# A change to a kernel

A Trainium2 kernel in raw Bass. Each change is traced through the code before it is run; then its result is given, and at the end why.

## The inputs

From the reference program:

~~~python
kernel_name = 'mk_gps_d1_gnn_r32_4b149e'
~~~

The reference program's inputs, by name, type and shape:

~~~text
x: float32 [3125, 256]
src: int32 [53125]
dst: int32 [53125]
edge_type_400: int32 [53125]
L0_gnn_rel1: float32 [400, 256]
L0_gnn_W_in1: float32 [256, 256]
L0_gnn_W_out1: float32 [256, 256]
L0_gnn_W_loop1: float32 [256, 256]
L0_gnn_b1: float32 [256]
L0_gnn_rel2: float32 [400, 256]
L0_gnn_W_in2: float32 [256, 256]
L0_gnn_W_out2: float32 [256, 256]
L0_gnn_W_loop2: float32 [256, 256]
L0_gnn_b2: float32 [256]
L0_gnn_res: float32 [1]
L0_gnn_mu_w: float32 [256, 256]
L0_gnn_mu_b: float32 [256]
L0_mix_Wq: float32 [4, 256, 256]
L0_mix_Wk: float32 [4, 256, 256]
L0_mix_Wv: float32 [4, 256, 256]
L0_mix_Wo: float32 [4, 256, 256]
L0_mix_bo: float32 [4, 256]
L0_mix_ln1_g: float32 [4, 256]
L0_mix_ln1_b: float32 [4, 256]
L0_mix_W1: float32 [4, 256, 1024]
L0_mix_b1: float32 [4, 1024]
L0_mix_W2: float32 [4, 1024, 256]
L0_mix_b2: float32 [4, 256]
L0_mix_ln2_g: float32 [4, 256]
L0_mix_ln2_b: float32 [4, 256]
L0_ffn_sW1: float32 [256, 256]
L0_ffn_sb1: float32 [256]
L0_ffn_sW2: float32 [256, 128]
L0_ffn_sb2: float32 [128]
L0_ffn_sW3: float32 [128, 256]
L0_ffn_sb3: float32 [256]
L0_ffn_eW1: float32 [4, 256, 128]
L0_ffn_eb1: float32 [4, 128]
L0_ffn_eW2: float32 [4, 128, 64]
L0_ffn_eb2: float32 [4, 64]
L0_ffn_eW3: float32 [4, 64, 256]
L0_ffn_eb3: float32 [4, 256]
L0_ffn_gW: float32 [256, 4]
L0_ffn_gb: float32 [4]
~~~

## The kernel

This version passes the check below. Parts that the changes do not touch are left out, as marked.

~~~python
from contextlib import ExitStack
import numpy as np
import concourse.bass as bass
from concourse import mybir
F32 = mybir.dt.float32
I32 = mybir.dt.int32
ALU = mybir.AluOpType
ACT = mybir.ActivationFunctionType
AX = mybir.AxisListType.X
ds = bass.ds
P = 128
D = 256
KC = D // P
T = 125
EP = P
GT = 5
HEADS, DH = 8, 32
# ... lines 18 to 21 left out
RING = 8
SLOTS = 4
# ... lines 24 to 32 stand in the diff
    E = io["src"].shape[0]
    L, _, FF = io["L0_mix_W1"].shape
    FC = FF // P
    NT = N // T
    NG = NT // GT
# ... lines 38 to 43 left out
    at_joint, at_group, steps = {}, {}, sum(STEPS_FRONT)
    for lay in range(L):
        at_joint[lay] = steps
# ... lines 47 to 53 left out
    RU, UW, BU = RING // UNIT, WIN // UNIT, BLOCK // UNIT
# ... lines 55 to 63 left out
    SCALE = float(DH) ** -0.25
# ... lines 65 to 69 left out
    KM = 8
# ... lines 71 to 77 left out
    with ExitStack() as ctx:
        def sb(name, shape, dt=F32):
            return ctx.enter_context(nc.sbuf_tensor(name, shape, dt))
        def sem(name):
            return ctx.enter_context(nc.semaphore(name))
        def bank(name):
            return ctx.enter_context(nc.psum_tensor(name, [P, 512], F32))
        ps_seg = [bank("ps_seg0"), bank("ps_seg1")]
        ps_hid = [bank("ps_hid0"), bank("ps_hid1")]
        ps_dn, ps_kv, ps_x1, ps_x2 = bank("ps_down"), bank("ps_kv"), bank("ps_x1"), bank("ps_x2")
        def halves(b):
            return [b[:, 0:D], b[:, D:2 * D]]
        ps_down, ps_b, (ps_turn_a, ps_q) = halves(ps_dn), halves(ps_x1), halves(ps_x2)
        ps_qT = [(ps_x2, 0), (ps_x2, 1), (ps_x1, 0), (ps_x1, 1), (ps_x2, 0)]
        ps_two, ps_turn = [ps_dn, ps_kv], [ps_x1, ps_x2]
        xres = sb("xres", [T, NT, D])
        qT_all = sb("qT_all", [P, NT, KC * T])
        accp = sb("acc", [P, 2 * NT, AW])
        acc = accp[0:T]
        wqkv = sb("wqkv", [P, KC, 3 * D])
        wo = sb("wo", [P, KC, D])
        wff = sb("wff", [P, 2 * KC * FF])
        w1 = wff[:, 0:KC * FF].rearrange("p (c f) -> p c f", c=KC)
        w2 = wff[:, KC * FF:].rearrange("p (f d) -> p f d", f=FC)
        ln1p = sb("ln1p", [P, 2, KC])
# ... lines 103 to 119 left out
        ones = sb("ones", [P, P])
        head_mask = sb("head_mask", [P, P])
        zeros = sb("zeros", [T, AW])
        xh = sb("xh", [T, GT, D])
        hT = sb("hT", [P, GT, KC, T])
        gT = sb("gT", [P, 2, FC, T])
        xha = sb("xha", [T, 2, D])
        hTa = sb("hTa", [P, 2, KC, T])
        kv5p = sb("kv5", [P, GT, 2 * KC, P + 1])
# ... lines 129 to 136 stand in the diff
        ctxacc = sb("ctxacc", [P, KC, P + 1])
        ctxm, ctxT = kdiag, sb("ctxT", [P, KC, P])
# ... lines 139 to 142 left out
        mv = sb("mv", [T, GT, 2])
        var = sb("var", [T, GT])
        seed = sb("seed", [T, GT], I32)
# ... lines 146 to 151 stand in the diff
        flat_s = qT_all[:, :, :].rearrange("p t n -> p (t n)")
        flat_r = rg[:, :, :].rearrange("p r d -> p (r d)")
# ... lines 154 to 190 left out
        part = sb("part", [T, 1])
# ... lines 192 to 251 left out
        s_xha = sem("front_xh_ready")
        s_tra = counted("front_xh_transposed", 2)
        s_hTa = counted("front_hT_ready", 1)
        s_kv = sem("kv_done")
        s_kve = counted("kv_copied", 1)
        s_q = counted("q_done", 2)
        s_qe = counted("q_copied", 1)
        s_km = sem("kmax_dve")
        s_kmT = sem("kmax_transposed")
        s_kdg = sem("kmax_diagonal")
        s_kmB = sem("kmax_spread")
        s_ks = sem("k_shifted")
        s_ke = sem("k_exp")
        s_kf = sem("context_fade_ready")
        s_ctx = counted("context_done", 1)
        s_cacc = counted("context_added", 1)
        s_qd = sem("q_dve")
        s_qs = sem("q_shifted")
        s_qx = sem("q_exp")
        s_qn = sem("q_normed")
        s_qtr = counted("q_transposed", 1)
        s_qTe = counted("qT_copied", 1)
# ... lines 274 to 278 left out
        s_ao = counted("attention_done", 1)
# ... lines 280 to 285 left out
        s_gel = counted("gelu_done", 2)
        s_fo = counted("ffn_done", 1)
        s_xf = counted("x_ffn_added", 1)
# ... lines 289 to 324 left out
        class Chain:
            def __init__(self, eng, s, base=0):
                self.eng, self.s, self.base, self.n = eng, s, base, 0
# ... lines 328 to 335 left out
        def inv_sqrt(dve, chain, variance, v, bits, y, t, between=lambda: None):
# ... lines 337 to 350 left out
        def norm_stats(dve, chain, rows, between=lambda: None):
# ... lines 352 to 374 left out
        def transpose_rows(pe, dst, rows):
            for c in range(KC):
                ins = pe.transpose(dst[:, c * T:(c + 1) * T], rows[:, c * P:(c + 1) * P], ident[0:T, 0:T])
            return ins
        def pair(j):
            return j // 2 * 2, min(j // 2 * 2 + 2, GT)
# ... lines 381 to 394 left out
        def is_last(gi):
            return gi == NG - 1
        def is_first(gi):
            return gi == 0
        def marks(lay, gi):
            n = STEPS_GROUP[lay][gi] // UNIT
            if lay < L - 1:
                at = dict(up0=2, up1=4, down0=5, up2=7, down1=8, up3=10, down2=11, up4=13, down3=14, ctx=15, end=16)
# ... lines 403 to 412 stand in the diff
        for name, cols in (("mu", KC * D), ("sW1", KC * D), ("sW2", KC * P), ("sW3", D), ("eW1", NX * KC * P),
                           ("eW2", NX * EH2), ("eW3", NX * D), ("gW", KC * NX)):
            offs[name] = (at, at + cols)
            at += cols
        assert at <= 2 * KC * FF
# ... lines 418 to 452 left out
        def load_w1(eng, lay):
            eng.dma_start(w1, rows_of(io["L0_mix_W1"][lay])).then_inc(s_w1, 16)
            eng.dma_start(b1p[:, :], columns(io["L0_mix_b1"][lay]),
                         allow_slow_non_contiguous=True).then_inc(s_w1, 16)
        def load_w2(eng, lay):
            eng.dma_start(w2, rows_of(io["L0_mix_W2"][lay])).then_inc(s_w2, 16)
# ... lines 459 to 463 left out
        def _(sp):
# ... lines 465 to 498 left out
            for m in range(GL):
                sp.dma_start(rel_d[:, m * D:(m + 1) * D], io[f"L0_gnn_rel{m + 1}"]).then_inc(s_rel, 16)
            load_qkv(sp, 0)
            sp.dma_start(res_b[:, :], io["L0_gnn_res"].partition_broadcast(T)).then_inc(s_par, 16)
            load_wo(sp, 0)
            load_ln2(sp, 0)
            load_b2(sp, 0)
# ... lines 506 to 513 stand in the diff
                        sp.wait_ge(s_edge[u], it * (2 * 16 * UNIT) + 2 * 16 * UNIT)
                    sp.dma_start(rel2_d[ds(it * (RING // BLOCK) + h, 1)].rearrange("o p (s d) -> p (o s) d", d=D),
                                 rg[:, h * BLOCK:(h + 1) * BLOCK, D:]).then_inc(s_r2st[h], 16)
            sp.wait_ge(s_tr, DENSE_LAYER * NT + (DENSE_GROUP + 2) * GT)
            dense_rows(0)
            for st in s_r2st:
                sp.wait_ge(st, 16 * (STEPS2 // RING) + 16)
            for k in range(SLOTS):
                sp.wait_ge(s_h1[k], 16 * (len(range(k, NT, SLOTS)) + 1))
# ... lines 523 to 534 left out
        def _(pool):
# ... lines 536 to 543 left out
            for ch, (at, _end) in enumerate(CHUNKS):
                pool.iota(enum_i[:, ch, :], [[1, EP]], base=at, channel_multiplier=EP)
            pool.iota(iota_i, [[1, T]], base=0, channel_multiplier=0).then_inc(s_ppool, 1)
            pool.wait_ge(s_ppool, 1)
            pool.affine_select(out=ident[:, :], in_=ident[:, :], compare_op=ALU.not_equal, fill=1.0, base=0,
                               pattern=[[-1, P]], channel_multiplier=1)
# ... lines 550 to 556 stand in the diff
            pool.wait_ge(s_tab, 1)
            for g in range(GL):
# ... lines 559 to 634 left out
        def _(dve):
# ... lines 636 to 734 left out
            def edge_units(base, per, first=False):
# ... lines 736 to 751 left out
                def unit():
                    k = done[0]
                    done[0] += 1
                    before = k // UW - 1 if not (first and k < UW) else None
# ... lines 756 to 766 left out
                    else:
                        dve.wait_ge(s_edge[k % RU], (n + 1 + STEPS2 // RING) * (16 * UNIT))
                        at = t0 + k * UNIT
# ... lines 770 to 774 left out
                def upto(k):
                    while done[0] < k:
                        unit()
                def one(most):
                    if done[0] < most:
                        unit()
                def flush():
                    assert done[0] * UNIT == per
                    row_numbers(per // WIN - 1)
                    add(per // WIN - 1)
                return upto, one, flush
# ... lines 786 to 791 stand in the diff
                    self.la = la
                    self.km = Chain(dve, s_km, self.grp * KM + (la + 1))
                    self.qd = Chain(dve, s_qd, self.grp * 3)
                def row(self, j):
                    return x_row(self.ga * GT + j)
                def stats(self, between):
                    hold(dve, s_xr, self.grp + 1)
                    stats_of("a", self.la, self.ga, self.row, between)
                def norm(self, j):
                    dve.wait_ge(s_tra, self.tn + (j + 1 if j else 2))
                    dve.tensor_scalar(xha[:, j % 2, :], self.row(j), mv[:, j, 0:1], rstd[:, j:j + 1], ALU.subtract, ALU.mult)\
                        .then_inc(s_xha, 1)
# ... lines 804 to 815 stand in the diff
                    dve.tensor_tensor(kdiag[:, :, :], ident[:, :].unsqueeze(1).broadcast_to([P, KC, P]),
                                      ktop[:, :].unsqueeze(2).broadcast_to([P, KC, P]), ALU.mult).then_inc(s_kdg, 1)
                    km(dve.tensor_tensor(kdrop[:, :], krun[:, :], ktop[:, :], ALU.subtract))
                    km.wait()
# ... lines 820 to 834 stand in the diff
                def q_max(self):
                    dve.wait_ge(s_qe, self.tn + (GT + 1))
                    self.qd(dve.tensor_reduce(qm[:, :], self.qh, AX, ALU.max))
                def q_shift(self):
                    self.qd.wait()
                    dve.tensor_tensor(self.qh, self.qh, self.qmb, ALU.subtract).then_inc(s_qs, 1)
                def q_sum(self):
                    dve.wait_ge(s_qx, self.grp + 1)
                    self.qd(dve.tensor_reduce(qm[:, :], self.qh, AX, ALU.add))
                    self.qd.wait()
                    self.qd(dve.reciprocal(qm[:, :], qm[:, :]))
                def q_scale(self):
                    self.qd.wait()
                    dve.tensor_tensor(self.qh, self.qh, self.qmb, ALU.mult).then_inc(s_qn, 1)
            class Feed:
                def __init__(self, lay, gi):
                    self.lay, self.gi, self.grp = lay, gi, gi + lay * NG
                    self.tn = (gi + lay * NG) * GT
                def row(self, j):
                    return x_row(self.gi * GT + j)
# ... lines 855 to 857 left out
                def stats(self, between, beside=lambda j: None):
                    def rows(j):
                        beside(j)
                        hold(dve, s_xa, self.tn + (j + 2))
                        return self.row(j)
                    stats_of("b", self.lay, self.gi, rows, between)
                def norm(self, j):
                    dve.wait_ge(s_tr, self.tn + (j + 1))
                    dve.tensor_scalar(xh[:, j, :], self.row(j), mv[:, j, 0:1], rstd[:, j:j + 1], ALU.subtract, ALU.mult)\
                        .then_inc(s_xh, 1)
# ... lines 868 to 872 left out
                def add_ffn(self, j):
                    if j == 0:
                        dve.wait_ge(s_b2, self.grp + 1)
                    dve.wait_ge(s_fo, self.tn + ((j if j < 3 else GT - 1) + 2))
                    dve.tensor_tensor(self.row(j), self.row(j), ps_down[j % 2][0:T, :], ALU.add).then_inc(s_xf, 1)
# ... lines 878 to 910 stand in the diff
                rs(dve.reciprocal(rsum[:, :], ctxacc[:, :, P]))
                rs.wait()
                for c in range(KC):
                    ins = dve.scalar_tensor_tensor(ctxm[:, c, :], ctxacc[:, c, 0:P], rsum[:, c:c + 1],
                                                   head_mask[:, :], ALU.mult, ALU.mult)
# ... lines 916 to 927 stand in the diff
                b.add_attention(0)
# ... lines 929 to 942 stand in the diff
                n = Feed(lay, gi + 1) if not is_last(gi) else None
                m = marks(lay, gi)
                upto(m["up0"])
                if f:
                    f.stats(lambda: one(m["up1"]))
# ... lines 948 to 1034 left out
            def dense(g):
# ... lines 1036 to 1050 left out
                def scale(t, j):
# ... lines 1052 to 1056 left out
                def update(t, j):
                    dve.wait_ge(s_dt, t + (g * NT + 1))
                    v = result(t, j)
                    dve.scalar_tensor_tensor(v, v, res_b[:, 0:1], staged[j % SLOTS][2], ALU.mult, ALU.add).then_inc(s_hn, 1)
                def dense_tile(t, j, first, last):
# ... lines 1062 to 1068 left out
                    dve.tensor_tensor(result(t, j), ps_two[j % 2][0:T, 0:D], gb_b[:, :], ALU.add).then_inc(s_db, 1)
                    if not first:
                        update(t - 1, j - 1)
                scale(0, 0)
                scale(1, 1)
                dense_tiles(dve, dense_tile)
                update(NT - 1, NT - 1)
                hold(dve, s_hn, (g + 1) * NT)
# ... lines 1077 to 1097 stand in the diff
            general(1)
            dense(1)
# ... lines 1100 to 1103 left out
            def stage_h2(gi):
                dve.wait_ge(s_etr, gi * GT + GT)
                dve.tensor_copy(qrow[:, :, :], acc[:, ds(gi * GT, GT), 0:D]).then_inc(s_erow, 1)
            def group_z(gi, last):
                ed = Chain(dve, s_ed, gi * NORM_STEPS + 1)
                def stats(j):
                    hold(dve, s_emz, gi * GT + (j + 2))
                    ed(dve.bn_stats(stat[:, j, :], z_row(gi * GT + j)))
# ... lines 1112 to 1144 left out
            def spread(v):
# ... lines 1146 to 1197 left out
        def _(act):
            start(act, s_hTa, s_kve, s_qe, s_qTe, s_hT, s_gel, s_dT, s_eT, s_exT, s_e1a, s_e2a)
            def copy(dst, src):
                return act.activation(dst, src, ACT.Identity)
            act.wait_ge(s_ln, LN0)
            for t in range(NT):
                ins = act.activation(xres[:, t, :], xres[:, t, :], ACT.Identity, bias=shift_all[:, t:t + 1],
                                     scale=rstd_all[:, t:t + 1])
# ... lines 1206 to 1211 stand in the diff
                def norm_out(self, j):
                    act.wait_ge(s_tra, self.tn + (j + 3))
                    act.wait_ge(s_q, self.tn + (j + 1 if j else 2))
                    for c in range(KC):
                        ins = act.activation(hTa[:, j % 2, c, :], ps_turn_a[:, c * T:(c + 1) * T], ACT.Identity,
                                             bias=ln1p[:, 1, c:c + 1], scale=ln1p[:, 0, c:c + 1])
                    ins.then_inc(s_hTa, 1)
                def kv_out(self, j):
                    if j == 0:
                        act.wait_ge(s_ctx, self.grp + 1)
                    act.wait_ge(s_kv, self.tn + (j + 1))
                    copy(kv5[:, j, :, 0:P], ps_kv[0:T, :].rearrange("p (c d) -> p c d", d=P)).then_inc(s_kve, 1)
                def q_out(self, j):
                    if j == 0:
                        act.wait_ge(s_qtr, self.tn + 1)
                    act.wait_ge(s_q, self.tn + (j + 3))
                    if j < GT - 1:
                        act.wait_ge(s_tra, self.tn + (j + 4))
                    copy(qrow[:, j, :], ps_q[0:T, :]).then_inc(s_qe, 1)
                def k_exp(self):
                    act.wait_ge(s_km, self.grp * KM + (self.la + 8))
# ... lines 1233 to 1242 stand in the diff
                    for j in range(0, GT, 2):
                        z = pair(j)[1]
                        act.wait_ge(s_qtr, self.tn + (z + 1))
                        copy(qT_all[:, self.ga * GT + j:self.ga * GT + z, :],
                             ps_qT[j][0][:, 0:(z - j) * D].rearrange("p (j n) -> p j n", n=D)[:, :, 0:KC * T])\
                            .then_inc(s_qTe, z - j)
            class Feed:
                def __init__(self, lay, gi):
                    self.tn = (gi + lay * NG) * GT
                def norm_out(self, j):
                    z = pair(j)[1]
                    act.wait_ge(s_tr, self.tn + (GT + z))
                    turned = ps_x1[:, 0:(z - j) * D].rearrange("p (j n) -> p j n", n=D)
                    for c in range(KC):
                        ins = act.activation(hT[:, j:z, c, :], turned[:, :, c * T:(c + 1) * T], ACT.Identity,
                                             bias=ln2p[:, 1, c:c + 1], scale=ln2p[:, 0, c:c + 1])
                    ins.then_inc(s_hT, z - j)
                def gelu(self, j):
                    act.wait_ge(s_fo, self.tn + (j if j else 1))
                    for hf in range(2):
                        act.wait_ge(s_up, self.tn * 2 + (2 * j + hf + 1))
                        for f in range(FC // 2):
                            ff = hf * (FC // 2) + f
# ... lines 1266 to 1285 stand in the diff
                else:
                    load_graph(act, GL - 1)
# ... lines 1288 to 1344 left out
            def dense(g):
                def dense_tanh(t, j):
                    act.wait_ge(s_db, t + (g * NT + 3))
                    row = h_new[j % SLOTS] if g == 0 else at_tile(acc, t)[:, 0:D]
                    act.activation(row, row, ACT.Tanh).then_inc(s_dt, 1)
                def dense_tile(t, j, first, last):
# ... lines 1351 to 1353 left out
                    copy(gT[:, j % 2, 4:6, :].rearrange("p f t -> p (f t)"), ps_hid[1][:, 0:2 * T]).then_inc(s_dT, 1)
                    if not first:
                        dense_tanh(t - 1, j - 1)
                dense_tiles(act, dense_tile)
# ... lines 1358 to 1365 stand in the diff
                    act.wait_ge(s_wqkv, (lay + 2) * (5 * 16))
                for gi in range(NG):
                    if dense_before(lay, gi):
                        act.wait_ge(s_ctx, (lay + 1) * NG + gi)
# ... lines 1370 to 1408 left out
        def _(pe):
# ... lines 1410 to 1427 left out
            def edge_units(base, per):
                u0, w0 = base // UNIT, base // WIN
                done = [0]
                def upto(k):
                    while done[0] < k:
# ... lines 1433 to 1438 left out
                        for s in range(u * UNIT, (u + 1) * UNIT):
                            ins = pe.matmul(ps_seg[(base // WIN + w) % 2][0:T, 0:AW], hot[:, s % RING, :], xg[:, s % RING, :],
                                            start=s % WIN == 0, stop=s % WIN == WIN - 1)
# ... lines 1442 to 1447 stand in the diff
                def turn(self, j):
                    if j == 0:
                        pe.wait_ge(s_qTe, self.tn + 1)
                    pe.wait_ge(s_hTa, self.tn + (j + 1))
                    pe.wait_ge(s_xha, self.tn + (j + 1))
                    transpose_rows(pe, ps_turn_a, xha[:, j % 2, :]).then_inc(s_tra, 1)
                def qkv(self, j):
                    pe.wait_ge(s_hTa, self.tn + (j + 2))
                    if j == 0:
                        pe.wait_ge(s_cacc, self.grp + 1)
# ... lines 1458 to 1460 left out
                    ins.then_inc(s_kv, 1)
                    pe.wait_ge(s_qe, self.tn + (j + 1))
                    for c in range(KC):
                        ins = pe.matmul(ps_q[0:T, :], hTa[:, j % 2, c, :], wqkv[:, c, 0:D], start=c == 0, stop=c == KC - 1)
                    ins.then_inc(s_q, 1)
                def k_top(self):
                    pe.wait_ge(s_km, self.grp * KM + (self.la + 5))
                    pe.wait_ge(s_kve, self.tn + (GT + 1))
                    transpose_rows(pe, ps_kv, kmax[:, :]).then_inc(s_kmT, 1)
# ... lines 1470 to 1483 stand in the diff
                    if j == 0:
                        pe.wait_ge(s_qn, self.grp + 1)
                    if j == GT - 1:
                        pe.wait_ge(s_qTe, self.tn + 3)
                    b, half = ps_qT[j]
                    transpose_rows(pe, halves(b)[half], qrow[:, j, :]).then_inc(s_qtr, 1)
            class Feed:
                def __init__(self, lay, gi):
                    self.lay, self.gi = lay, gi
                    self.tn = (gi + lay * NG) * GT
# ... lines 1494 to 1504 left out
                def turn(self, j):
                    pe.wait_ge(s_hT, self.tn + (pair(j)[0] + 1))
                    pe.wait_ge(s_xh, self.tn + (j + 1))
                    transpose_rows(pe, ps_b[j % 2], xh[:, j, :]).then_inc(s_tr, 1)
# ... lines 1509 to 1519 left out
                def down(self, j):
                    pe.wait_ge(s_xf, self.tn + (min(j, 3) + 1))
                    pe.wait_ge(s_gel, self.tn * 2 + (2 * j + 4))
                    for f in range(FC):
# ... lines 1524 to 1561 stand in the diff
                    ins = pe.matmul(ps_kv[:, c * D:(c + 1) * D], ctxT[:, c, :], wo[:, c, :], start=True, stop=c > 0)
# ... lines 1563 to 1580 stand in the diff
                f = Front(lay + 1, gi - 1) if lay < L - 1 and not is_first(gi) else None
                b = Feed(lay, gi)
                n = Feed(lay, gi + 1) if not is_last(gi) else None
# ... lines 1584 to 1654 left out
            def dense(g):
# ... lines 1656 to 1679 left out
                turn_sums(0, 0)
                dense_tiles(pe, dense_tile)
# ... lines 1682 to 1694 stand in the diff
                    if dense_before(lay, gi):
                        general(0)
                        dense(0)
                    iteration(lay, gi, edge_units(at_group[lay, gi], STEPS_GROUP[lay][gi]))
# ... lines 1699 to 1775 left out
def kernel(**inputs):
# ... lines 1777 to 1780 left out
    for name, value in inputs.items():
        a = np.ascontiguousarray(value)
        arrays[name] = a
        io[name] = nc.dram_tensor(name, a.shape, mybir.dt.from_np(a.dtype), kind="ExternalInput").ap()
# ... lines 1785 to 1787 left out
~~~

## The check

Each version is built for the chip and then run in the instruction-level simulator with its race detector on. The run must end, and the outputs must be finite and agree with the reference within bounds. A version can fail by a data race, a semaphore race, a deadlock, NaN or inf, wrong values, a read of memory that it has not written, or a refusal by the build. The simulator fills memory that was never written with NaN and refuses most reads of bytes that still belong to an earlier tile.

## Change 1, to the kernel above

~~~diff
--- before.py
+++ after.py
@@ -24,9 +24,9 @@
 UNIT = 2
 WIN = 8
 BLOCK = 4
-STEPS_FRONT = (16, 16, 16, 8, 8)
-STEPS_JOINT = (0, 32, 32, 40)
-STEPS_GROUP = ((24, 24, 24, 24, 24), (24, 24, 24, 24, 24), (24, 24, 32, 32, 32), (56, 56, 56, 56, 56))
+STEPS_FRONT = (16, 16, 16, 16, 16)
+STEPS_JOINT = (16, 24, 24, 40)
+STEPS_GROUP = ((24, 16, 24, 24, 24), (24, 16, 24, 24, 24), (24, 24, 32, 32, 32), (56, 56, 56, 56, 56))
 DENSE_LAYER, DENSE_GROUP = 2, 2
 def build(nc, io, out):
     N = io["x"].shape[0]
@@ -129,8 +129,10 @@
         kv5 = kv5p[0:T]
         wg = [t.rearrange("p (m c n) -> p m c n", m=3, c=KC) for t in
               (kv5p[:, :, :, :].rearrange("p j c n -> p (j c n)")[:, 0:3 * KC * D], wqkv[:, :, :].rearrange("p c n -> p (c n)"))]
-        k5, v5 = kv5[:, :, 0:KC, 0:P], kv5[:, :, KC:, :]
         qrow = sb("qrow", [T, GT, D])
+        kv5s = [kv5, wff[0:T, 0:GT * 2 * KC * (P + 1)].rearrange("p (j c n) -> p j c n", j=GT, c=2 * KC)]
+        k5s, v5s = [b[:, :, 0:KC, 0:P] for b in kv5s], [b[:, :, KC:, :] for b in kv5s]
+        k5 = k5s[0]
         kmax = sb("kmax", [T, D])
         ktop, krun, kdrop, kfade = (sb(n, [P, KC]) for n in ("ktop", "krun", "kdrop", "kfade"))
         kdiag = sb("kdiag", [P, KC, P])
@@ -146,6 +148,7 @@
         rstd = sb("rstd", [T, GT])
         tmp = sb("tmp", [T, GT])
         norm = qm[:, 0:NT]
+        qrows = [qrow, xh]
         staged = [(xg[0:T, k, 0:D], rg2[0:T, k, :], xh[:, k, :]) for k in range(SLOTS)]
         h_new = [rg2[0:T, SLOTS + k, :] for k in range(SLOTS)]
         flat_g = gT[:, :, :, :].rearrange("p s f t -> p (s f t)")
@@ -403,10 +406,17 @@
             else:
                 at = dict(up0=4, up1=8, down0=9, up2=13, down1=14, up3=18, down2=19, up4=23, down3=24, ctx=24, end=24)
             return {m: -(-n * k // at["end"]) for m, k in at.items()}
+        def front_marks(ga):
+            return [-(-STEPS_FRONT[ga] // UNIT * k // GT) for k in range(1, GT + 1)]
         def joint_marks(la):
             n = STEPS_JOINT[la] // UNIT
-            front = n // 2
-            return [front] + [front + (n - front) * k // 4 for k in (1, 2, 3)] + [n]
+            parts = dict(head=3, tile0=2, tile1=2, tile2=2, tile3=2, tile4=2) if la else {}
+            parts.update(spread=2, ctx=4, turned=1, wo=1, attended=2, end=4)
+            m, k = {}, 0
+            for name, part in parts.items():
+                k += part
+                m[name] = n * k // sum(parts.values())
+            return m
         def dense_before(lay, gi):
             return (lay, gi) == (DENSE_LAYER, DENSE_GROUP)
         offs, at = {}, 0
@@ -506,8 +516,6 @@
             for gi in range(NG):
                 sp.wait_ge(s_xr, gi + 1)
                 sp.dma_start(group_rows(xn_d, gi), x_rows(gi)).then_inc(s_xn_st, 16)
-            load_w1(sp, 0)
-            load_w2(sp, 0)
             with sp.Fori(0, STEPS2 // RING) as it:
                 for h in range(RING // BLOCK):
                     for u in range(h * BU, (h + 1) * BU):
@@ -550,7 +558,8 @@
             pool.affine_select(out=quad_first, in_=quad_first, compare_op=ALU.not_equal, fill=1.0, base=0,
                                pattern=[[-WIN, SCH // WIN], [0, WIN]], channel_multiplier=1)
             pool.memset(xg[:, :, D:AW], 1.0)
-            pool.memset(v5[:, :, :, P:P + 1], 1.0)
+            for v5 in v5s:
+                pool.memset(v5[:, :, :, P:P + 1], 1.0)
             pool.tensor_copy(iota_t[:, :], iota_i).then_inc(s_const, 1)
             pool.memset(zeros[:, :], 0.0)
             pool.memset(acc[:, :, :], 0.0).then_inc(s_zero, 1)
@@ -786,6 +795,7 @@
             def stats_of(kind, lay, gi, rows, between):
                 norm_stats(dve, Chain(dve, s_ln, norm_index(kind, lay, gi) * NORM_STEPS + LN0), rows, between)
             class Front:
+                k5, ps_chain = k5s[0], ps_kv
                 def __init__(self, la, ga):
                     self.ga, self.grp = ga, ga + la * NG
                     self.tn = (ga + la * NG) * GT
@@ -804,12 +814,12 @@
                 def k_max(self, j):
                     self.km.wait()
                     dve.wait_ge(s_kve, self.tn + (j + 2))
-                    so_far = kmax[:, :].rearrange("p (c n) -> p c n", c=KC) if j > 1 else k5[:, 0, :, :]
-                    self.km(dve.tensor_tensor(kmax[:, :].rearrange("p (c n) -> p c n", c=KC), so_far, k5[:, j, :, :], ALU.max))
+                    so_far = kmax[:, :].rearrange("p (c n) -> p c n", c=KC) if j > 1 else self.k5[:, 0, :, :]
+                    self.km(dve.tensor_tensor(kmax[:, :].rearrange("p (c n) -> p c n", c=KC), so_far, self.k5[:, j, :, :], ALU.max))
                 def k_top(self):
                     dve.wait_ge(s_kmT, self.grp + 1)
                     km = self.km
-                    km(dve.tensor_reduce(ktop[:, :], ps_kv[:, 0:KC * T].rearrange("p (c t) -> p c t", c=KC), AX, ALU.max))
+                    km(dve.tensor_reduce(ktop[:, :], self.ps_chain[:, 0:KC * T].rearrange("p (c t) -> p c t", c=KC), AX, ALU.max))
                     km.wait()
                     km(dve.tensor_tensor(ktop[:, :], ktop[:, :], krun[:, :], ALU.max))
                     km.wait()
@@ -820,15 +830,15 @@
                     km(dve.tensor_copy(krun[:, :], ktop[:, :]))
                 def k_shift(self):
                     dve.wait_ge(s_kmB, self.grp + 1)
-                    top = ps_kv[0:T, D:2 * D].rearrange("p (c n) -> p c n", c=KC)
-                    dve.tensor_tensor(k5, k5, top.unsqueeze(1).broadcast_to([T, GT, KC, P]), ALU.subtract).then_inc(s_ks, 1)
+                    top = self.ps_chain[0:T, D:2 * D].rearrange("p (c n) -> p c n", c=KC)
+                    dve.tensor_tensor(self.k5, self.k5, top.unsqueeze(1).broadcast_to([T, GT, KC, P]), ALU.subtract).then_inc(s_ks, 1)
                 def add_context(self):
                     dve.wait_ge(s_ctx, self.grp + 2)
                     dve.wait_ge(s_kf, self.grp + 1)
                     dve.wait_ge(s_cacc, self.grp + 1)
                     for c in range(KC):
                         ins = dve.scalar_tensor_tensor(ctxacc[:, c, :], ctxacc[:, c, :], kfade[:, c:c + 1],
-                                                       ps_kv[:, c * (P + 1):(c + 1) * (P + 1)], ALU.mult, ALU.add)
+                                                       self.ps_chain[:, c * (P + 1):(c + 1) * (P + 1)], ALU.mult, ALU.add)
                     ins.then_inc(s_cacc, 1)
                 qh = qrow[:, :, :].rearrange("p j (h e) -> p (j h) e", e=DH)
                 qmb = qm[:, :].unsqueeze(2).broadcast_to([T, GT * HEADS, DH])
@@ -878,33 +888,69 @@
                     if j == GT - 1:
                         dve.wait_ge(s_xf, self.tn + (GT + 1))
                         dve.sem_inc(s_xr, 1)
-            def front_alone(la, ga, units, upto, one):
-                f = Front(la, ga)
-                f.stats(lambda: one(units // 4))
-                for j in range(2):
-                    f.norm(j)
-                upto(units // 4)
+            class Alone(Front):
+                def __init__(self, la, ga):
+                    super().__init__(la, ga)
+                    self.fresh, self.ps_chain = la > 0 or ga == 0, ps_hid[0]
+                    self.k5 = k5s[0 if la else ga % 2]
+                    self.qh = qrows[0 if la else ga % 2][:, :, :].rearrange("p j (h e) -> p (j h) e", e=DH)
+                def norm(self, j):
+                    dve.wait_ge(s_tra, self.tn + (2 if self.fresh and j == 0 else j + 1))
+                    dve.tensor_scalar(xha[:, (self.tn + j) % 2, :], self.row(j), mv[:, j, 0:1], rstd[:, j:j + 1],
+                                      ALU.subtract, ALU.mult).then_inc(s_xha, 1)
+                def head(self, between):
+                    self.stats(between)
+                    self.norm(0)
+                    self.norm(1)
+            def front_tiles(f, before, after, m, upto, one):
+                if before:
+                    before.k_max(GT - 1)
                 f.norm(2)
+                upto(m[0])
+                if before:
+                    before.q_max()
+                    before.k_top()
+                    before.q_shift()
                 f.norm(3)
+                upto(m[1])
+                if before:
+                    before.k_shift()
                 f.k_max(1)
                 f.norm(4)
-                upto(units // 2)
-                for j in range(2, GT):
-                    f.k_max(j)
+                upto(m[2])
+                if before:
+                    before.q_sum()
+                    before.q_scale()
+                f.k_max(2)
+                if after:
+                    after.stats(lambda: one(m[3]))
+                upto(m[3])
+                f.k_max(3)
+                if after:
+                    after.norm(0)
+                    after.norm(1)
+                upto(m[4])
+                if before:
+                    before.add_context()
+            def front_end(f, m, upto):
+                f.k_max(GT - 1)
+                f.k_top()
                 f.q_max()
-                upto(units // 2 + units // 8)
-                f.k_top()
+                upto(m["spread"])
+                f.k_shift()
                 f.q_shift()
-                upto(units // 2 + units // 4)
-                f.k_shift()
                 f.q_sum()
                 f.q_scale()
+                upto(m["ctx"])
                 f.add_context()
-                upto(units)
             def joint(la, upto, one):
                 m = joint_marks(la)
+                f = Alone(la, NG - 1)
                 if la:
-                    front_alone(la, NG - 1, m[0], upto, one)
+                    f.head(lambda: one(m["head"]))
+                    upto(m["head"])
+                    front_tiles(f, None, None, [m[f"tile{j}"] for j in range(GT)], upto, one)
+                front_end(f, m, upto)
                 km = Chain(dve, s_km, (la + 1) * (NG * KM) + (la + 1))
                 dve.wait_ge(s_cacc, (la + 1) * NG + 1)
                 rs = Chain(dve, s_cm, la * 2)
@@ -916,12 +962,10 @@
                 rs(ins)
                 km.wait()
                 km(dve.memset(krun[:, :], LOWEST))
-                if la:
-                    upto(m[1])
+                upto(m["turned"])
                 dve.wait_ge(s_ctT, la + 1)
                 dve.tensor_copy(ctxT[:, :, :].rearrange("p c d -> p (c d)"), ps_kv[:, 0:D]).then_inc(s_cmT, 1)
-                if la:
-                    upto(m[2])
+                upto(m["wo"])
                 dve.wait_ge(s_cw, la + 1)
                 dve.tensor_copy(cwo[:, :, :].rearrange("p c d -> p (c d)"), ps_kv[:, :]).then_inc(s_cwr, 1)
                 b = Feed(la, 0)
@@ -929,14 +973,12 @@
                 def beside(j):
                     if j + 1 < GT:
                         b.add_attention(j + 1)
-                b.stats((lambda: one(m[3])) if la else (lambda: None), beside)
+                b.stats(lambda: one(m["attended"]), beside)
                 for j in range(GT):
                     b.norm(j)
-                if la:
-                    upto(m[3])
+                upto(m["attended"])
                 b.add_b2()
-                if la:
-                    upto(m[4])
+                upto(m["end"])
             def iteration(lay, gi, upto, one):
                 f = Front(lay + 1, gi - 1) if lay < L - 1 and not is_first(gi) else None
                 b = Feed(lay, gi)
@@ -1077,21 +1119,22 @@
                 if g == 0:
                     dve.wait_ge(s_azero, NT)
             at = 0
+            fronts = [Alone(0, ga) for ga in range(NG)]
+            fronts[0].head(lambda: None)
             for ga, per in enumerate(STEPS_FRONT):
                 upto, one, _ = edge_units(at, per, first=ga == 0)
-                front_alone(0, ga, per // UNIT, upto, one)
+                front_tiles(fronts[ga], None if ga == 0 else fronts[ga - 1], None if is_last(ga) else fronts[ga + 1],
+                            front_marks(ga), upto, one)
                 at += per
-            joint(0, None, None)
             for lay in range(L):
-                if lay:
-                    upto, one, flush = edge_units(at_joint[lay], STEPS_JOINT[lay])
-                    joint(lay, upto, one)
+                upto, one, _ = edge_units(at_joint[lay], STEPS_JOINT[lay])
+                joint(lay, upto, one)
                 for gi in range(NG):
                     if dense_before(lay, gi):
                         flush()
                         general(0)
                         dense(0)
-                        dve.memset(v5[:, :, :, P:P + 1], 1.0)
+                        dve.memset(v5s[0][:, :, :, P:P + 1], 1.0)
                     upto, one, flush = edge_units(at_group[lay, gi], STEPS_GROUP[lay][gi], first=dense_before(lay, gi))
                     iteration(lay, gi, upto, one)
             flush()
@@ -1206,6 +1249,7 @@
                 if t % GT == GT - 1:
                     ins.then_inc(s_xr, 1)
             class Front:
+                k5, qrow = k5s[0], qrows[0]
                 def __init__(self, la, ga):
                     self.ga, self.grp, self.la = ga, ga + la * NG, la
                     self.tn = (ga + la * NG) * GT
@@ -1233,10 +1277,10 @@
                     act.wait_ge(s_cacc, self.grp + 1)
                     act.activation(kfade[:, :], kdrop[:, :], ACT.Exp, scale=SCALE).then_inc(s_kf, 1)
                     act.wait_ge(s_ks, self.grp + 1)
-                    act.activation(k5, k5, ACT.Exp, scale=SCALE).then_inc(s_ke, 1)
+                    act.activation(self.k5, self.k5, ACT.Exp, scale=SCALE).then_inc(s_ke, 1)
                 def q_exp(self):
                     act.wait_ge(s_qs, self.grp + 1)
-                    act.activation(qrow[:, :, :], qrow[:, :, :], ACT.Exp, scale=SCALE).then_inc(s_qx, 1)
+                    act.activation(self.qrow[:, :, :], self.qrow[:, :, :], ACT.Exp, scale=SCALE).then_inc(s_qx, 1)
                 def qT_out(self):
                     if self.la:
                         act.wait_ge(s_ao, self.tn + (GT + 1 - NT))
@@ -1266,20 +1310,75 @@
                             ins = act.activation(gT[:, j % 2, ff, :], ps_hid[hf][:, f * T:(f + 1) * T],
                                                  ACT.Gelu, bias=b1p[:, ff:ff + 1])
                         ins.then_inc(s_gel, 1)
-            def front_alone(la, ga):
-                f = Front(la, ga)
-                f.norm_out(0)
-                for j in range(GT):
-                    f.kv_out(j)
-                    f.q_out(j)
-                    if j + 1 < GT:
-                        f.norm_out(j + 1)
+            class Alone(Front):
+                def __init__(self, la, ga):
+                    super().__init__(la, ga)
+                    self.fresh = la > 0 or ga == 0
+                    self.kv5, self.k5 = (t[0 if la else ga % 2] for t in (kv5s, k5s))
+                    self.qrow = qrows[0 if la else ga % 2]
+                    self.back = 0 if la else min(ga, 1)
+                def norm_out(self, j):
+                    act.wait_ge(s_tra, self.tn + (j + 3))
+                    act.wait_ge(s_q, self.tn + (2 if self.fresh and j == 0 else j + 1))
+                    for c in range(KC):
+                        ins = act.activation(hTa[:, (self.tn + j) % 2, c, :], ps_x1[:, c * T:(c + 1) * T], ACT.Identity,
+                                             bias=ln1p[:, 1, c:c + 1], scale=ln1p[:, 0, c:c + 1])
+                    ins.then_inc(s_hTa, 1)
+                def kv_out(self, j):
+                    if j == 0:
+                        act.wait_ge(s_ctx, self.grp + 1 - self.back)
+                    act.wait_ge(s_kv, self.tn + (j + 1))
+                    copy(self.kv5[:, j, :, 0:P], ps_two[(self.tn + j) % 2][0:T, :].rearrange("p (c d) -> p c d", d=P))\
+                        .then_inc(s_kve, 1)
+                def q_out(self, j):
+                    if j == 0:
+                        act.wait_ge(s_qtr, self.tn + 1 - self.back * GT)
+                    act.wait_ge(s_q, self.tn + (j + 3))
+                    copy(self.qrow[:, j, :], ps_q[0:T, :]).then_inc(s_qe, 1)
+                def qT_out(self, j):
+                    z = pair(j)[1]
+                    if self.la and j == 0:
+                        act.wait_ge(s_ao, self.tn + (GT + 1 - NT))
+                    act.wait_ge(s_qtr, self.tn + (z + 1))
+                    copy(qT_all[:, self.ga * GT + j:self.ga * GT + z, :],
+                         ps_hid[1][:, 0:(z - j) * D].rearrange("p (j n) -> p j n", n=D)[:, :, 0:KC * T]).then_inc(s_qTe, z - j)
+            def front_tiles(f, before, after):
+                f.norm_out(1)
+                f.kv_out(0)
+                f.q_out(0)
+                f.norm_out(2)
+                f.kv_out(1)
+                f.q_out(1)
+                if before:
+                    before.q_exp()
+                f.norm_out(3)
+                f.kv_out(2)
+                f.q_out(2)
+                if before:
+                    before.k_exp()
+                f.norm_out(4)
+                f.kv_out(3)
+                f.q_out(3)
+                if before:
+                    before.qT_out(0)
+                f.kv_out(4)
+                f.q_out(4)
+                if after:
+                    after.norm_out(0)
+                if before:
+                    before.qT_out(2)
+                    before.qT_out(4)
+            def front_end(f):
+                f.k_exp()
                 f.q_exp()
-                f.k_exp()
-                f.qT_out()
+                for j in range(0, GT, 2):
+                    f.qT_out(j)
             def joint(la):
+                f = Alone(la, NG - 1)
                 if la:
-                    front_alone(la, NG - 1)
+                    f.norm_out(0)
+                    front_tiles(f, None, None)
+                front_end(f)
                 act.wait_ge(s_q, (la + 1) * NT + 2)
                 if la < L - 1:
                     load_qkv(act, la + 1)
@@ -1358,8 +1457,13 @@
                 dense_tanh(NT - 1, NT - 1)
             act.wait_ge(s_wqkv, 5 * 16)
             act.wait_ge(s_tab, 1)
+            fronts = [Alone(0, ga) for ga in range(NG)]
+            fronts[0].norm_out(0)
             for ga in range(NG):
-                front_alone(0, ga)
+                front_tiles(fronts[ga], None if ga == 0 else fronts[ga - 1], None if is_last(ga) else fronts[ga + 1])
+            act.wait_ge(s_ctx, NG)
+            load_w1(act, 0)
+            load_w2(act, 0)
             for lay in range(L):
                 joint(lay)
                 if lay < L - 1:
@@ -1442,6 +1546,7 @@
                         ins.then_inc(s_seg, 1)
                 return upto
             class Front:
+                kv5, ps_chain = kv5s[0], ps_kv
                 def __init__(self, la, ga):
                     self.la, self.grp = la, ga + la * NG
                     self.tn = (ga + la * NG) * GT
@@ -1470,14 +1575,14 @@
                 def k_spread(self):
                     pe.wait_ge(s_kdg, self.grp + 1)
                     for c in range(KC):
-                        ins = pe.matmul(ps_kv[0:T, D + c * P:D + (c + 1) * P], ones[:, 0:T], kdiag[:, c, :], start=True,
+                        ins = pe.matmul(self.ps_chain[0:T, D + c * P:D + (c + 1) * P], ones[:, 0:T], kdiag[:, c, :], start=True,
                                         stop=True)
                     ins.then_inc(s_kmB, 1)
                 def context(self):
                     pe.wait_ge(s_ke, self.grp + 1)
                     for c in range(KC):
                         for j in range(GT):
-                            ins = pe.matmul(ps_kv[:, c * (P + 1):(c + 1) * (P + 1)], kv5[:, j, c, 0:P], kv5[:, j, KC + c, :],
+                            ins = pe.matmul(self.ps_chain[:, c * (P + 1):(c + 1) * (P + 1)], self.kv5[:, j, c, 0:P], self.kv5[:, j, KC + c, :],
                                             start=j == 0, stop=j == GT - 1)
                     ins.then_inc(s_ctx, 1)
                 def turn_q(self, j):
@@ -1524,38 +1629,95 @@
                         ins = pe.matmul(ps_down[j % 2][0:T, :], gT[:, j % 2, f, :], w2[:, f, :],
                                         start=f == 0, stop=f == FC - 1)
                     ins.then_inc(s_fo, 1)
-            def front_alone(la, ga, units, upto):
-                f = Front(la, ga)
-                f.turn(0)
+            class Alone(Front):
+                def __init__(self, la, ga):
+                    super().__init__(la, ga)
+                    self.ga, self.ps_chain = ga, ps_hid[0]
+                    self.kv5, self.qrow = kv5s[0 if la else ga % 2], qrows[0 if la else ga % 2]
+                def turn(self, j):
+                    if self.la and j == 0:
+                        pe.wait_ge(s_qTe, self.tn + 1)
+                    pe.wait_ge(s_hTa, self.tn + (j + 1))
+                    pe.wait_ge(s_xha, self.tn + (j + 1))
+                    transpose_rows(pe, ps_x1, xha[:, (self.tn + j) % 2, :]).then_inc(s_tra, 1)
+                def qkv(self, j):
+                    pe.wait_ge(s_hTa, self.tn + (j + 2))
+                    if self.la and j == 0:
+                        pe.wait_ge(s_cacc, self.grp + 1)
+                        pe.wait_ge(s_xf, self.la * NT + 1)
+                    if self.tn + j:
+                        pe.wait_ge(s_kve, self.tn + j)
+                    for c in range(KC):
+                        ins = pe.matmul(ps_two[(self.tn + j) % 2][0:T, :], hTa[:, (self.tn + j) % 2, c, :], wqkv[:, c, D:],
+                                        start=c == 0, stop=c == KC - 1)
+                    ins.then_inc(s_kv, 1)
+                    pe.wait_ge(s_qe, self.tn + (j + 1))
+                    for c in range(KC):
+                        ins = pe.matmul(ps_q[0:T, :], hTa[:, (self.tn + j) % 2, c, :], wqkv[:, c, 0:D], start=c == 0,
+                                        stop=c == KC - 1)
+                    ins.then_inc(s_q, 1)
+                def k_top(self):
+                    pe.wait_ge(s_km, self.grp * KM + (self.la + 5))
+                    pe.wait_ge(s_cacc, self.grp + 1)
+                    if self.la:
+                        pe.wait_ge(s_gel, self.la * (2 * NT) + 2)
+                    transpose_rows(pe, ps_hid[0], kmax[:, :]).then_inc(s_kmT, 1)
+                def turn_q(self, j):
+                    if j == 0:
+                        pe.wait_ge(s_qn, self.grp + 1)
+                    pe.wait_ge(s_qTe, self.tn + (pair(j)[0] + 1))
+                    transpose_rows(pe, halves(ps_hid[1])[j % 2], self.qrow[:, j, :]).then_inc(s_qtr, 1)
+            def front_tiles(f, before, after, m, upto):
+                f.turn(1)
                 f.qkv(0)
-                f.turn(1)
-                upto(units // 4)
+                if before:
+                    before.k_top()
+                upto(m[0])
+                f.turn(2)
                 f.qkv(1)
-                f.turn(2)
+                if before:
+                    before.k_spread()
+                upto(m[1])
+                f.turn(3)
                 f.qkv(2)
-                f.turn(3)
-                upto(units // 2)
+                upto(m[2])
+                f.turn(4)
                 f.qkv(3)
-                f.turn(4)
+                if before:
+                    before.context()
+                    before.turn_q(0)
+                    before.turn_q(1)
+                upto(m[3])
                 f.qkv(4)
-                upto(units // 2 + units // 8)
+                if after:
+                    after.turn(0)
+                if before:
+                    before.turn_q(2)
+                    before.turn_q(3)
+                upto(m[4])
+                if before:
+                    before.turn_q(4)
+            def front_end(f, m, upto):
                 f.k_top()
-                upto(units // 2 + units // 4)
                 f.k_spread()
+                upto(m["spread"])
                 f.context()
                 for j in range(GT):
                     f.turn_q(j)
-                upto(units)
+                upto(m["ctx"])
             def joint(la, upto):
                 m = joint_marks(la)
+                f = Alone(la, NG - 1)
                 if la:
-                    front_alone(la, NG - 1, m[0], upto)
+                    upto(m["head"])
+                    f.turn(0)
+                    front_tiles(f, None, None, [m[f"tile{j}"] for j in range(GT)], upto)
+                front_end(f, m, upto)
                 pe.wait_ge(s_cm, la * 2 + 2)
                 for c in range(KC):
                     ins = pe.transpose(ps_kv[:, c * P:(c + 1) * P], ctxm[:, c, :], ident[:, :])
                 ins.then_inc(s_ctT, 1)
-                if la:
-                    upto(m[1])
+                upto(m["turned"])
                 pe.wait_ge(s_wo, (la + 1) * 32)
                 pe.wait_ge(s_cmT, la + 1)
                 for c in range(KC):
@@ -1563,18 +1725,15 @@
                     if c == 0:
                         pe.matmul(ps_kv[:, 0:D], head_mask[0:1, :], bo_b[0:1, :], start=False, stop=True)
                 ins.then_inc(s_cw, 1)
-                if la:
-                    upto(m[2])
+                upto(m["wo"])
                 b = Feed(la, 0)
                 pe.wait_ge(s_qTe, (la + 1) * NT + 1)
                 for j in range(GT):
                     b.attend(j)
-                if la:
-                    upto(m[3])
+                upto(m["attended"])
                 for j in range(GT):
                     b.turn(j)
-                if la:
-                    upto(m[4])
+                upto(m["end"])
                 pe.wait_ge(s_w1, (la + 1) * 32)
                 pe.wait_ge(s_w2, (la + 1) * 16)
             def iteration(lay, gi, upto):
@@ -1682,13 +1841,14 @@
                 pe.wait_ge(s_db, (g + 1) * NT + 2)
             at = 0
             pe.wait_ge(s_wqkv, 5 * 16)
+            fronts = [Alone(0, ga) for ga in range(NG)]
+            fronts[0].turn(0)
             for ga, per in enumerate(STEPS_FRONT):
-                front_alone(0, ga, per // UNIT, edge_units(at, per))
+                front_tiles(fronts[ga], None if ga == 0 else fronts[ga - 1], None if is_last(ga) else fronts[ga + 1],
+                            front_marks(ga), edge_units(at, per))
                 at += per
-            joint(0, None)
             for lay in range(L):
-                if lay:
-                    joint(lay, edge_units(at_joint[lay], STEPS_JOINT[lay]))
+                joint(lay, edge_units(at_joint[lay], STEPS_JOINT[lay]))
                 if lay < L - 1:
                     pe.wait_ge(s_wqkv, (lay + 2) * (5 * 16))
                 for gi in range(NG):
~~~

### Trace

1. The diff, hunk by hunk.
   - Step tables: STEPS_FRONT, STEPS_JOINT and STEPS_GROUP change, and layer 0's joint now has 16 steps.
   - Buffers: `kv5s`, `k5s` and `v5s` gain a second copy inside `wff`. `qrows = [qrow, xh]`.
   - Marks: new `front_marks` and named `joint_marks`.
   - SP: `load_w1`/`load_w2` for layer 0 leave SP and go to ACT after `s_ctx >= NG`.
   - Pool: memsets both ones-columns.
   - DVE: class `Alone`, plus `front_tiles`/`front_end`, which pipeline two groups. It touches s_km, s_tra, s_kve and `ps_hid[0]`.
   - ACT: `Alone` reads `ps_x1`, `ps_two` and `ps_hid[1]`.
   - PE: `Alone` writes the same banks. `joint(0)` now runs edge units.

2. Step totals. Before: front 64, joints 104, groups 120+120+144+280. After: 80, 104, 112+112+144+280. Both sum to 832. Up to (2,2) the old count is 64+0+32+32+120+120+48 = 416, and the new one is 80+16+24+24+112+112+48 = 416. Every entry is a multiple of WIN = 8, so the dense split stays put.

3. Does the second kv5 fit in `wff` and leave it in time? It takes 5·4·129 = 2580 columns of 4·FF. `ff` and `4:6` show FC of at least 6, so at least 3072 columns exist. `s_ctx` starts at 1, and the context of group g brings it to g+2. `act.wait_ge(s_ctx, NG)` therefore means group 3, the last odd group, has been read before the weights land. For refills, `act.wait_ge(s_ctx, self.grp + 1 - self.back)` gives 3 for group 3, which is group 1's context. That is exact.

4. `xh` as the second qrow. Group 3 waits for s_qtr at 15+1−5 = 11. The counter starts at 1, and tiles 0..9 bring it to 11, so group 1 is already transposed out.

5. PSUM rotation. `qkv` tile i waits for `s_kve >= i`. With a start of 1, that means tile i−2 has been copied out of the same `ps_two` bank. `ps_x1`: turn i waits for s_hTa ≥ i+1, which is norm_out i−1 done. `ps_hid[1]`: `turn_q(2)` waits for tn+3 and `turn_q(4)` for tn+5, each the previous pair copied. `ps_hid[0]`: PE `k_top` waits for `s_cacc >= grp+1`. For la > 0, `s_gel` at la·50+2 and `s_xf` at la·25+1 cover the earlier FFN readers. No bank has two unordered engines here.

6. xha/hTa parity. `norm(j)` waits for s_tra ≥ tn+j+1. With a start of 2, that is turn tn+j−2, the same slot's last reader. For la = 1, tn = 45, so j = 0 uses slot 1 and j = 1 uses slot 0. The fresh wait of tn+2 drains all earlier turns. Closed.

7. Can the pipelined front deadlock? The marks for 8 units are 2, 4, 5, 7, 8. On DVE, `before.k_top` needs PE's `before.k_top`, which stands ahead of PE's `upto(m[0])`. DVE `k_shift` needs `k_spread`, ahead of PE's `upto(m[1])`. DVE's sixth unit may need window 0, which PE finishes at `upto(m[1])` = 4. ACT `q_exp` needs `q_shift`, which needs nothing later from ACT. `turn_q(2)` needs `qT_out(0)`, which precedes ACT's `kv_out(4)`. No cycle shows in the printed lines.

8. The joint for layer 3: 20 units with wo = 20·21//27 = 15 and attended = 20·23//27 = 17, the same values as the old 15 and 17. Layer 0 gives wo 4 and attended 5, with window 0 complete at 4. No new cycle.

9. Per-object state on DVE. `Front.__init__` sets `self.km = Chain(dve, s_km, self.grp * KM + (la + 1))`, and Chain stores `self.n` as 0. The Chain bodies are left out, but `self.base`, `self.n` and the uses `km(ins)`, `km.wait()` show a running count: a wait is for base+n. In the front loop one object, `fronts[ga]`, serves `k_max(1)` to `k_max(3)`, and the same object as `before` does `k_max(GT - 1)` and `k_top`. Groups 0..3 are consistent: n goes 1..8.

10. What about group 4 of layer 0? `fronts[4]` runs `k_max(1..3)` in `front_tiles`, so its n is 3 and s_km reaches base+3, with base = 4·8+1 = 33, that is 36. Then `joint(0, ...)` does `f = Alone(la, NG - 1)`, a new object with n = 0. Under `if la:` nothing runs for la = 0, and `front_end(f, m, upto)` uses this fresh object. For la > 0 the same object runs the tiles and the end, so only layer 0 is affected.

11. By hand for that `f`:
    - `k_max(4)`: `self.km.wait()` asks for 33, where 36 is needed for k_max(3)'s write of `kmax`. `s_kve` does not cover it, since kv_out(4) does not depend on k_max(3).
    - s_km then becomes 37 and n = 1. `k_top` waits for s_kmT, whose PE side needs 4·8+0+5 = 37, so kmax is complete there.
    - `tensor_reduce` into `ktop` makes n = 2, and its completion will bring s_km to 38.
    - `km.wait()` asks for 33+2 = 35, already passed at 37.
    - `tensor_tensor(ktop, ktop, krun, max)` thus reads `ktop` with nothing between it and the reduce before it on DVE.
    - The next wait is for 36, also passed, before the `kdiag` multiply reads `ktop`. Then `kdrop` has the same weakness.

12. Does engine order close it? DVE is a FIFO queue, but the Trainium skill's VectorE page says its drain does not make a same-engine read-after-write safe without a semaphore. These waits are the code's own guard for that, and they are now already satisfied. No other instruction or wait stands between reduce and max.

13. The `qd` chain of the new object starts at grp·3 with no earlier q step, so it is sound. ACT and PE `Alone` objects keep no counts.

14. Weighing: the rotation, aliasing and pipeline check out. The fault is the fresh Chain in `joint(0)`, certain on every schedule: the waits lag by three, and `ktop` and `kmax` are read unordered after their writes. The forecast is a data race reported on DVE at the end of layer 0's front, ahead of any value comparison.

Verdict before the run: it fails with a data race (chance of passing: 6 in 100).

### Result

The version failed with a data race.

~~~text
RaceCondition: Single-core race (core 0)
READ(kmax) without proper synchronization with prior op WRITE(kmax) which is DVE instruction #430, but this READ is only synchronized with DVE instructions through #429.
Prior Instruction I-1910 : DVE TensorTensor wait:S[kv_copied]>=25 out=[dt.float32@kmax_set:[[256, 125], [1, 256]]] in=[dt.float32@kmax_set:[[256, 125], [1, 256]], dt.float32@kv5_set+1548:[[2580, 125], [129, 2], [1, 128]]] op=AluOpType.max  update:S[kmax_dve]++1
Current Instruction I-1922 : DVE TensorTensor wait:S[kv_copied]>=26 out=[dt.float32@kmax_set:[[256, 125], [1, 256]]] in=[dt.float32@kmax_set:[[256, 125], [1, 256]], dt.float32@kv5_set+2064:[[2580, 125], [129, 2], [1, 128]]] op=AluOpType.max  update:S[kmax_dve]++1
~~~

## Trying a fix

Steps 10 and 11 found this fault. I-1910, waiting for `kv_copied>=25`, is `k_max(3)` of `fronts[4]`; I-1922, waiting for `>=26`, is `k_max(4)` on the new `Alone`, whose chain asks for 33. It needs 36, so `joint(0)` has to carry on with `fronts[-1]`.

~~~diff
--- before.py
+++ after.py
@@ -946,5 +946,5 @@
             def joint(la, upto, one):
                 m = joint_marks(la)
-                f = Alone(la, NG - 1)
+                f = Alone(la, NG - 1) if la else fronts[-1]
                 if la:
                     f.head(lambda: one(m["head"]))
~~~

`fronts` is bound before `joint` is called, so layer 0's last group keeps n = 3 and its waits become 36 to 41, meeting the joint's base of 41. Later layers already use one object, and the PE and ACT objects keep no counts. No count or space changes. The remaining risk is a fault that the race hid, in the joint's new edge units, the weights loaded over the second kv buffer, or the banks in later layers. Chance of passing: 77 in 100.

The patched version passed the check.

The run confirms that continuing `fronts[-1]` cures the fault in the simulator; the patched version was not run on a chip. It restores the intended waits and gives up no overlap and no part of the change. Setting `f.km.n` to 3 for layer 0 in `joint` would do as well. The forecast's "its waits become 36 to 41" is not exact: the object's waits are for 36, 38, 39 and 40, and 41 is the count that its last step reaches.

## Why change 1 failed

The deciding rule, from the VectorE page of the Trainium skill, is that program order on DVE does not make a read-after-write safe. Before the change, one `Front` served all of `front_alone`, so its count never restarted within a group.

Other DVE work, at least the two instructions of `before.add_context()`, separates the `kmax` pair, and the page says that one intervening op removed the stale read. The `tensor_reduce` into `ktop` and the max that reads it are adjacent, so a chip could read stale values there (not run).

The trace in hindsight. Steps 9 to 11 decided it and hold. Step 9 inferred the left-out `Chain` bodies from their uses, and both runs bear that out. The message reports the first of the unordered reads that step 11 lists and does not reach those of `ktop`. They share the cause: the wait after the reduce asked for 35 where 38 is needed. The patched version passes with them ordered. It also settles, for the simulator, the rotation, aliasing and deadlock doubts of steps 3 to 8.

To carry over. When a change splits one object's work across two call sites, check that any running wait count kept in the object carries over. A new object with count zero waits for values already reached, and on DVE program order does not replace that wait.
